# A change to a kernel

A Trainium2 kernel in raw Bass. Each change is traced through the code before it is run; then its result is given, and at the end why.

## The inputs

From the reference program:

~~~python
kernel_name = 'mk_metaformer_d1_conv_nchw256_r4_01f3b1'
~~~

The reference program's inputs, by name, type and shape:

~~~text
x: float32 [8, 64, 32, 32]
L0_conv_Wqkv: float32 [192, 64]
L0_conv_bqkv: float32 [192]
L0_conv_Wout: float32 [64, 64]
L0_conv_bout: float32 [64]
L0_ffn_Wr: float32 [64, 8]
L0_ffn_br: float32 [8]
L0_ffn_W1: float32 [8, 64, 128]
L0_ffn_b1: float32 [8, 128]
L0_ffn_W2: float32 [8, 128, 64]
L0_ffn_b2: float32 [8, 64]
L0_ffn_gamma: float32 [64]
L0_ffn_beta: float32 [64]
~~~

## The kernel

This version passes the check below. Parts that the changes do not touch are left out, as marked.

~~~python
from contextlib import ExitStack
import concourse.bass as bass
from concourse import mybir
from concourse.alu_op_type import AluOpType as ALU
F32 = mybir.dt.float32
F16 = mybir.dt.float16
BF16 = mybir.dt.bfloat16
U32 = mybir.dt.uint32
ACT = mybir.ActivationFunctionType
AX_X = mybir.AxisListType.X
P = 128
B, C, N = 8, 64, 1024
NP = B // 2
CH = N // P
G2 = 2 * CH
HALF = N // 2
HEADS = 8
D = C // HEADS
E, F = 8, 128
TOP = 2
CAPACITY = float(-(-(B * N * 5 // 4) // E))
EPS_C, EPS_T = 1e-6, 1e-5
S_U, S_W = 16.0, 64.0
_COLS = [("wT", 3 * C + E), ("wvT", C), ("woT", C), ("bk", C), ("b2T", E), ("b1T", E), ("br", E),
         ("bq", 1), ("bv", 1), ("bout", 1), ("gamma", 1), ("beta", 1)]
_CONS = [("ident", P), ("cen2", P), ("cend", P), ("mean2", 32), ("mask", C)]
_CONB = [("sel", CH * P), ("identb", P), ("cenr", C)]
def offsets(cols):
    at, out = 0, {}
    for name, n in cols:
        out[name] = (at, at + n)
        at += n
    return out, at
OFF_W, W_COLS = offsets(_COLS)
OFF_C, C_COLS = offsets(_CONS)
OFF_B, B_COLS = offsets(_CONB)
def build_program(nc, x_tok, x_cha, small, w12, consts, constb, out):
    with ExitStack() as ctx:
        def sb(name, shape, dt=F32):
            return ctx.enter_context(nc.sbuf_tensor(name, shape, dt))
        def sem(name):
            return ctx.enter_context(nc.semaphore(name))
# ... lines 43 to 45 left out
        w12_sb = sb("w12_sb", [P, E * F])
        XT = sb("XT", [P, NP, N])
        X = sb("X", [P, NP, N])
        T = sb("T", [P, NP, N])
        UT = sb("UT", [P, NP, CH, P + 2])
        U = sb("U", [P, NP, N])
        SQ = sb("SQ", [P, 2, N])
        UF = sb("UF", [P, NP, N])
        HI = sb("HI", [P, NP, N], F16)
        LO = sb("LO", [P, NP, N], F16)
        ST = sb("ST", [P, B, N], F16)
        H = sb("H", [P, 2, 2, N])
        ZS, V, OUT = U, XT, XT
# ... lines 59 to 61 left out
        w1hl = sb("w1hl", [P, E, 2, F], F16)
        w2c = sb("w2c", [P, E * C])
        b2c = sb("b2c", [P, E])
        bst = sb("bst", [P, 2, 2 * G2, 6])
        cmp1 = sb("cmp1", [P, 2, 4, 2 * G2])
        rt1 = sb("rt1", [P, 2, 2 * G2])
# ... lines 68 to 74 left out
        A = sb("A", [P, 2, 2, C])
# ... lines 76 to 78 left out
        RW = sb("RW", [P, 2, HALF])
        cmp2 = sb("cmp2", [P, 2, 4, 2 * G2])
        seed = sb("seed", [P, 2 * G2], U32)
        nwt = sb("nwt", [P, 3, 2 * G2])
# ... lines 83 to 87 left out
        RR = sb("RR", [3 * G2, 2, P], BF16)
# ... lines 89 to 102 left out
        c2 = sb("c2", [P, NP])
        def w(name, p0=0, p1=P):
            a, b = OFF_W[name]
            return wsm[p0:p1, a:b]
        def cf(name, p0=0, p1=P):
            a, b = OFF_C[name]
            return cst[p0:p1, a:b]
        def cb(name, p0=0, p1=P):
            a, b = OFF_B[name]
            return cstb[p0:p1, a:b]
        def moments_of(bank):
            return bank.rearrange("p (s h q r) -> p s h q r", s=2, h=2, r=32)[:, :, :, :, 0:2]
        def by_half(ap):
            return ap.rearrange("p (q h b) -> p h q b", h=2, b=2)
        WQ, WK, WR = slice(0, C), slice(C, 2 * C), slice(3 * C, 3 * C + E)
        pA = ctx.enter_context(nc.psum_tensor("pA", [P, N], F32))
        pB = ctx.enter_context(nc.psum_tensor("pB", [P, N], F32))
        pC = ctx.enter_context(nc.psum_tensor("pC", [P, N], F32))
        pS = ctx.enter_context(nc.psum_tensor("pS", [P, HALF], F32))
        pM = ctx.enter_context(nc.psum_tensor("pM", [P, HALF], F32))
        ut, rb, cv = pA, pC, pC
        h_ps, y_ps, rb3 = [pA, pB], pC, pS
        G1 = P + 2
        small_bank = [pS, pB]
        def pair_view(ap):
            return ap.rearrange("p (l c) -> p l c", l=2)
# ... lines 129 to 133 left out
        ps_w2 = pB[:, HALF:N]
# ... lines 135 to 137 left out
        s_cst, s_cstb, s_wsm, s_w12 = sem("s_cst"), sem("s_cstb"), sem("s_wsm"), sem("s_w12")
# ... lines 139 to 143 left out
        names = ("ones clear onesm wrb sw wcp wcv gram gs tb u p1 p1s s_ps sms exs a_sb b1 b1s mt mts cbs conv t sq row rw mom "
                 "v1 v2 pow1 pow2 red2 r3 rt rr rb uf hi lo w1p w1h w1l w2p w2v lg rexp1 rexp2 rexp3 rx1 rx2 rx3 wkd top "
                 "g1 g2 c2d mm1 gelu mm2 zs sq3 row3 rw3 mom3 red3 pow3 s3 rt3 rr3 rb3 vv fin tbeta dve pool").split()
        s = {n: sem("s_" + n) for n in names}
        block = ctx.enter_context(nc.Block())
        def scale_tokens(engine, queue, p):
            g, l = p // 2, p % 2
            queue.wait_ge(s["pow1"], g + 1)
            queue.wait_ge(s["ones"], 1)
            engine.tensor_tensor(
                UT[:, p, :, 1:P + 1].rearrange("p j (b c) -> p j b c", b=2),
                XT[:, p, :].rearrange("p (j b c) -> p j b c", b=2, c=C),
                rt1[:, g, l * G2:(l + 1) * G2].rearrange("p (j b) -> p j b", b=2).unsqueeze(3)
                .broadcast_to([P, CH, 2, C]), ALU.mult).then_inc(s_ut[p], 1)
        @block.sync
        def _(sp):
            for p in range(NP):
                sp.dma_start(XT[:, p, :], x_tok[:, p, :]).then_inc(s_xt[p], 16)
            for p in range(NP):
                sp.dma_start(X[:, p, :], x_cha[:, p, :]).then_inc(s_x[p], 16)
            sp.dma_start(w12_sb[:, :], w12).then_inc(s_w12, 16)
            for p in range(NP):
                for half, src, done in ((0, HI, s["hi"]), (1, LO, s["lo"])):
                    sp.wait_ge(done, p + 1)
                    for b in range(2):
                        sp.dma_start(ST[half * C:(half + 1) * C, 2 * p + b, :],
                                     src[b * C:(b + 1) * C, p, :]).then_inc(s_st[p], 16)
            for p in range(NP):
                for h in range(2):
                    cols = slice(h * HALF, (h + 1) * HALF)
                    sp.wait_ge(s["fin"], 2 * p + h + 1)
                    sp.dma_start(out[:, p, cols], OUT[:, p, cols]).then_inc(s_out[p], 16)
            for p in range(NP):
                sp.wait_ge(s_out[p], 32)
        @block.scalar
        def _(act):
            act.dma_start(wsm[:, :], small).then_inc(s_wsm, 16)
            act.dma_start(cst[:, :], consts).then_inc(s_cst, 16)
            act.dma_start(cstb[:, :], constb).then_inc(s_cstb, 16)
            def evac_gram(g):
                act.wait_ge(s["gram"], g + 1)
                nc.scalar.copy(Gs[:, g, :], ps_g[g]).then_inc(s["gs"], 1)
            def evac_u(p):
                act.wait_ge(s["tb"], p + 1)
                nc.scalar.copy(U[:, p, :], ut[:, :]).then_inc(s["u"], 1)
            def softmax_exp(g):
                act.wait_ge(s["sms"], g + 1)
                for l in range(2):
                    last = nc.scalar.activation(Ex[:, g, l, :], sm[:, g, l, :], ACT.Exp, bias=nmx[:, g, l:l + 1],
                                                accum_out=ssum[:, g, 0, l:l + 1])
                last.then_inc(s["exs"], 1)
            def evac_b1(g):
                act.wait_ge(s["b1"], g + 1)
                nc.scalar.copy(B1s[:, g, :, :], ps_b1[g]).then_inc(s["b1s"], 1)
            def evac_mt(g):
                act.wait_ge(s["mt"], g + 1)
                act.wait_ge(s["clear"], 1)
                for b in range(2):
                    rows = slice(b * C, (b + 1) * C)
                    last = nc.scalar.copy(MTs[rows, 2 * g:2 * g + 2, rows], ps_mt[g][rows, :, :])
                last.then_inc(s["mts"], 1)
            def square_t(p):
                act.wait_ge(s["t"], 2 * p + 2)
                if p >= 2:
                    act.wait_ge(s["row"], p - 1)
                nc.scalar.activation(SQ[:, p % 2, :], T[:, p, :], ACT.Square).then_inc(s["sq"], 1)
            def evac_rows(p):
                act.wait_ge(s["row"], p + 1)
                if p >= 2:
                    act.wait_ge(s["mom"], p - 1)
                nc.scalar.copy(RW[:, p % 2, :], pM[:, :]).then_inc(s["rw"], 1)
            def round_hi(p):
                act.wait_ge(s["uf"], p + 1)
                nc.scalar.copy(HI[:, p, :], UF[:, p, :]).then_inc(s["hi"], 1)
            act.wait_ge(s["wcp"], 1)
            nc.scalar.mul(wTc[:, WQ], pS[:, 0:C], D ** -0.5)
            nc.scalar.copy(wTc[:, C:3 * C + E], pS[:, C:3 * C + E])
            nc.scalar.mul(bqs[:, :], w("bq"), D ** -0.5)
            nc.scalar.copy(b2c[:, :], pS[:, 260:260 + E])
            nc.scalar.copy(wvc[:, :], pS[:, 300:300 + C]).then_inc(s["wcv"], 1)
            evac_gram(0)
            evac_u(0)
            evac_u(1)
            softmax_exp(0)
            evac_b1(0)
            evac_mt(0)
            evac_gram(1)
            evac_u(2)
            square_t(0)
            evac_u(3)
            square_t(1)
            softmax_exp(1)
            evac_rows(0)
            evac_b1(1)
            evac_mt(1)
            evac_rows(1)
            act.wait_ge(s["w1p"], 1)
            nc.scalar.mul(w1hl[:, :, 0, :], pA[:, :].rearrange("p (e f) -> p e f", e=E), S_W).then_inc(s["w1h"], 1)
            square_t(2)
            square_t(3)
            evac_rows(2)
            evac_rows(3)
            act.wait_ge(s["w2p"], 1)
            nc.scalar.copy(w2c[:, :], ps_w2).then_inc(s["w2v"], 1)
            for p in range(NP):
                round_hi(p)
            for n, src, dst in ((1, rout[:, 1, :], rout[:, 2, :]), (2, rx[:, 0, :], rx[:, 1, :]),
                                (3, rsm[:, 6, :], rsm[:, 7, :])):
                act.wait_ge(s[f"rx{n}"], 1)
                nc.scalar.activation(dst, src, ACT.Exp).then_inc(s[f"rexp{n}"], 1)
            def gelu(p, k, b):
                step = TOP * p + k
                act.wait_ge(s["mm1"], 2 * step + b + 1)
                if step >= 2:
                    act.wait_ge(s["mm2"], step - 1)
                nc.scalar.activation(H[:, step % 2, b, :], h_ps[b][:, :], ACT.Gelu,
                                     bias=b1g[:, p % 2, b, k:k + 1],
                                     scale=1.0 / (S_U * S_W)).then_inc(s["gelu"], 1)
            def square_z(p):
                act.wait_ge(s["zs"], p + 1)
                if p >= 2:
                    act.wait_ge(s["row3"], p - 1)
                nc.scalar.activation(SQ[:, p % 2, :], ZS[:, p, :], ACT.Square).then_inc(s["sq3"], 1)
            def evac_rows3(p):
                act.wait_ge(s["row3"], p + 1)
                if p >= 2:
                    act.wait_ge(s["mom3"], p - 1)
                nc.scalar.copy(RW[:, p % 2, 0:HALF // 2], pM[:, 0:HALF // 2]).then_inc(s["rw3"], 1)
            def add_beta(p):
                nc.scalar.activation(T[:, p, :], T[:, p, :], ACT.Identity, bias=w("beta")).then_inc(s["tbeta"], 1)
            for step in range(TOP * NP):
                p, k = step // TOP, step % TOP
                if k == 0 and p >= 2:
                    evac_rows3(p - 2)
                act.wait_ge(s["g1"], 2 * (step + 1))
                gelu(p, k, 0)
                gelu(p, k, 1)
                if k == 1 and p >= 1:
                    square_z(p - 1)
                if k == 0:
                    add_beta(p)
            evac_rows3(NP - 2)
            square_z(NP - 1)
            evac_rows3(NP - 1)
        @block.gpsimd
        def _(pool):
            count = [0]
            def link(ins):
                count[0] += 1
                ins.then_inc(s["pool"], 1)
                pool.wait_ge(s["pool"], count[0])
            nc.gpsimd.memset(UT[:, :, :, 0:P + 2:P + 1], 1.0).then_inc(s["ones"], 1)
            nc.gpsimd.memset(MTs[:, :, :], 0.0).then_inc(s["clear"], 1)
            def split3(b, n, src, done):
                to = slice(b, b + n)
                link(nc.gpsimd.tensor_copy(R3[:, to, 0, :], src))
                link(nc.gpsimd.tensor_tensor(rd[:, to, 0, :], src, R3[:, to, 0, :], ALU.subtract))
                link(nc.gpsimd.tensor_copy(R3[:, to, 1, :], rd[:, to, 0, :]))
                link(nc.gpsimd.tensor_tensor(rd[:, to, 1, :], rd[:, to, 0, :], R3[:, to, 1, :], ALU.subtract))
                nc.gpsimd.tensor_copy(R3[:, to, 2, :], rd[:, to, 1, :]).then_inc(done, 1)
            def scale1(p):
                scale_tokens(nc.gpsimd, pool, p)
            def low(p):
                pool.wait_ge(s["uf"], p + 1)
                pool.wait_ge(s["hi"], p + 1)
                nc.gpsimd.tensor_tensor(LO[:, p, :], UF[:, p, :], HI[:, p, :],
                                        ALU.subtract).then_inc(s["lo"], 1)
            def split_group(g):
                pool.wait_ge(s["pow2"], g + 1)
                if g >= 1:
                    pool.wait_ge(s["rt"], g)
                split3(0, 2, r2[:, 2 * g:2 * g + 2, :], s["r3"])
            def gather_w1(p):
                if p >= 2:
                    pool.wait_ge(s["mm1"], 2 * TOP * (p - 1))
                    pool.wait_ge(s["gelu"], 2 * TOP * (p - 1))
                regs = []
                for k in range(TOP):
# ... lines 322 to 330 left out
            def gather_w2(p, regs):
                if p >= 2:
                    pool.wait_ge(s["mm2"], TOP * (p - 1))
                    pool.wait_ge(s["c2d"], p - 1)
                for k in range(TOP):
                    for b in range(2):
                        e, wrep = regs[2 * k + b], wk[:, 2 * p + b, k:k + 1]
                        nc.gpsimd.tensor_tensor(b2g[:, p % 2, b, k:k + 1], b2c[:, bass.ds(e, 1)], wrep, ALU.mult)
                        nc.gpsimd.tensor_tensor(w2g[:, p % 2, b, k, :], w2c[:, bass.ds(e * C, C)],
                                                wrep.broadcast_to([P, C]), ALU.mult).then_inc(s["g2"], 1)
            nc.gpsimd.memset(ones_m[:, :], 1.0).then_inc(s["onesm"], 1)
            nc.gpsimd.memset(wrbd[:, :], 0.0).then_inc(s["onesm"], 1)
# ... lines 343 to 353 left out
            low(1)
            pool.wait_ge(s["w1l"], 1)
            pool.wait_ge(s["w2v"], 1)
            pool.wait_ge(s["top"], 1)
            regs = gather_w1(0)
# ... lines 359 to 373 left out
        def _(dve):
            count = [0]
            def link(ins, between=None):
                count[0] += 1
                ins.then_inc(s["dve"], 1)
                if between:
                    between()
                dve.wait_ge(s["dve"], count[0])
            def rsqrt(v, y, t, q, out, done, between=None):
                link(nc.vector.tensor_scalar(q, v.bitcast(U32), 1, None, ALU.logical_shift_right), between)
                link(nc.vector.tensor_scalar(y.bitcast(U32), q, -1.0, float(0x5F3759DF), ALU.mult, ALU.add), between)
                for n in range(3):
                    link(nc.vector.scalar_tensor_tensor(out=t, in0=y, scalar=-0.5, in1=y, op0=ALU.mult,
                                                        op1=ALU.mult), between)
                    link(nc.vector.tensor_tensor(t, t, v, ALU.mult), between)
                    to = out if n == 2 else y
                    ins = nc.vector.scalar_tensor_tensor(out=to, in0=t, scalar=1.5, in1=y, op0=ALU.add, op1=ALU.mult)
                    if n == 2:
                        ins.then_inc(done, 1)
                    else:
                        link(ins, between)
            def token_stats(i):
                p, g = i // G2, i % G2
                if g == 0:
                    dve.wait_ge(s_xt[p], 16)
                return nc.vector.bn_stats(bst[:, p // 2, i % (2 * G2), :], XT[:, p, g * C:(g + 1) * C])
            done_stats, last_stats = [0], [None]
            def more_stats():
                for _ in range(1):
                    if done_stats[0] < B * CH:
                        last_stats[0] = token_stats(done_stats[0])
                        done_stats[0] += 1
            def variance1(g, between=None):
                me, ve, mo, vo = (bst[:, g, :, i] for i in (1, 2, 4, 5))
                nc.vector.tensor_tensor(cmp1[:, g, 1, :], ve, vo, ALU.add)
                link(nc.vector.tensor_tensor(cmp1[:, g, 0, :], me, mo, ALU.subtract), between)
                link(nc.vector.tensor_tensor(cmp1[:, g, 2, :], cmp1[:, g, 0, :], cmp1[:, g, 0, :], ALU.mult), between)
                link(nc.vector.scalar_tensor_tensor(out=cmp1[:, g, 1, :], in0=cmp1[:, g, 2, :], scalar=C / 4.0,
                                                    in1=cmp1[:, g, 1, :], op0=ALU.mult, op1=ALU.add), between)
                link(nc.vector.tensor_scalar(cmp1[:, g, 3, :], cmp1[:, g, 1, :], 1.0 / C, EPS_C, ALU.mult,
                                             ALU.add), between)
            def scale1(p):
                scale_tokens(nc.vector, dve, p)
            def att_p1(g):
                dve.wait_ge(s["p1"], g + 1)
                bk = w("bk").unsqueeze(1).broadcast_to([P, 2, C])
                link(nc.vector.scalar_tensor_tensor(out=vbs[:, g, 0, :, :], in0=bk, scalar=float(N), in1=ps_vb[g],
                                                    op0=ALU.mult, op1=ALU.add))
                for l in range(2):
                    last = nc.vector.scalar_tensor_tensor(
                        out=p1s[:, g, l, :], in0=w("bk"), scalar=Gs[:, g, l * G1:l * G1 + 1], in1=ps_p1[g][:, l, :],
                        op0=ALU.mult, op1=ALU.add)
                last.then_inc(s["p1s"], 1)
                link(nc.vector.scalar_tensor_tensor(out=vbs[:, g, 1, :, :], in0=vbs[:, g, 0, :, :],
                                                    scalar=bqs[:, 0:1],
                                                    in1=cf("mask").unsqueeze(1).broadcast_to([P, 2, C]),
                                                    op0=ALU.mult, op1=ALU.add))
            def att_scores(g):
                dve.wait_ge(s["s_ps"], g + 1)
                link(nc.vector.tensor_tensor(sm[:, g, :, :], vbs[:, g, 1, :, :], ps_s[g], ALU.add))
                nc.vector.tensor_reduce(nmx[:, g, :], sm[:, g, :, :], AX_X, ALU.max, negate=True).then_inc(s["sms"], 1)
            def att_probs(g):
                dve.wait_ge(s["exs"], g + 1)
                link(nc.vector.reciprocal(ssum[:, g, 1, :], ssum[:, g, 0, :]))
                nc.vector.tensor_tensor(A[:, g, :, :], Ex[:, g, :, :],
                                        ssum[:, g, 1, :].unsqueeze(2).broadcast_to([P, 2, C]),
                                        ALU.mult).then_inc(s["a_sb"], 1)
            def att_bias(g):
                dve.wait_ge(s["mts"], g + 1)
                nc.vector.tensor_tensor(cbs[:, 2 * g:2 * g + 2], w("bout").broadcast_to([P, 2]), ps_cb[g],
                                        ALU.add).then_inc(s["cbs"], 1)
            def residual1(p):
                dve.wait_ge(s["cbs"], p // 2 + 1)
                dve.wait_ge(s_x[p], 16)
                for h in range(2):
                    cols = slice(h * HALF, (h + 1) * HALF)
                    dve.wait_ge(s["conv"], 2 * p + h + 1)
                    nc.vector.scalar_tensor_tensor(out=T[:, p, cols], in0=cv[:, cols], scalar=cbs[:, p:p + 1],
                                                   in1=X[:, p, cols], op0=ALU.add, op1=ALU.add).then_inc(s["t"], 1)
            def read_moments(p):
                dve.wait_ge(s["mom"], p + 1)
                g, cols = p // 2, slice(p % 2 * G2, (p % 2 + 1) * G2)
                pm = moments_of(pM)
                nc.vector.tensor_scalar(by_half(cmp2[:, g, 0, cols]), pm[:, 0], 1.0 / S_U, None, ALU.mult)
                nc.vector.tensor_scalar(by_half(cmp2[:, g, 1, cols]), pm[:, 1], 1.0 / S_U ** 2, EPS_T / S_U ** 2,
                                        ALU.mult, ALU.add).then_inc(s["red2"], 1)
            def rstd2(g):
                dve.wait_ge(s["red2"], 2 * (g + 1))
                link(nc.vector.tensor_tensor(cmp2[:, g, 2, :], cmp2[:, g, 0, :], cmp2[:, g, 0, :], ALU.mult))
                link(nc.vector.tensor_tensor(cmp2[:, g, 3, :], cmp2[:, g, 1, :], cmp2[:, g, 2, :], ALU.subtract))
                if g >= 1:
                    dve.wait_ge(s["pow2"], g)
                rsqrt(cmp2[:, g, 3, :], nwt[:, 0, :], nwt[:, 1, :], seed[:, :],
                      r2[:, 2 * g:2 * g + 2, :].rearrange("p l g -> p (l g)"), s["pow2"])
            def rows2(g):
                dve.wait_ge(s["rt"], g + 1)
                if g >= 1:
                    dve.wait_ge(s["rb"], 2 * g)
                nc.vector.tensor_copy(RR[:, :, :].rearrange("p l n -> p (l n)"), ps_rt2).then_inc(s["rr"], 1)
            def normal2(p):
                dve.wait_ge(s["rb"], p + 1)
                nc.vector.scalar_tensor_tensor(out=UF[:, p, :], in0=T[:, p, :], scalar=1.0, in1=rb[:, :],
                                               op0=ALU.mult, op1=ALU.mult,
                                               accum_out=su[:, p:p + 1]).then_inc(s["uf"], 1)
            for i in range(2 * G2):
                last = token_stats(i)
                done_stats[0] += 1
            link(last)
            variance1(0, more_stats)
            rsqrt(cmp1[:, 0, 3, :], nwt[:, 0, :], nwt[:, 1, :], seed[:, :], rt1[:, 0, :], s["pow1"], more_stats)
            scale1(0)
            while done_stats[0] < B * CH:
                more_stats()
            link(last_stats[0])
            hooks = [0]
            def attention_hook():
                hooks[0] += 1
                if hooks[0] == 6:
                    att_p1(0)
            variance1(1, attention_hook)
            rsqrt(cmp1[:, 1, 3, :], nwt[:, 0, :], nwt[:, 1, :], seed[:, :], rt1[:, 1, :], s["pow1"], attention_hook)
            scale1(2)
            att_scores(0)
            att_probs(0)
            att_bias(0)
            residual1(0)
            residual1(1)
            att_p1(1)
            att_scores(1)
            att_probs(1)
            read_moments(0)
            att_bias(1)
            residual1(2)
            residual1(3)
            read_moments(1)
            dve.wait_ge(s["w1p"], 1)
            dve.wait_ge(s["w1h"], 1)
            nc.vector.scalar_tensor_tensor(out=w1hl[:, :, 1, :], in0=pA[:, :].rearrange("p (e f) -> p e f", e=E),
                                           scalar=S_W, in1=w1hl[:, :, 0, :], op0=ALU.mult,
                                           op1=ALU.subtract).then_inc(s["w1l"], 1)
            rstd2(0)
            read_moments(2)
            rows2(0)
            normal2(0)
            read_moments(3)
            rstd2(1)
            normal2(1)
            rows2(1)
            normal2(2)
            normal2(3)
            def be(ap):
                return ap.rearrange("p (b e) -> p b e", e=E)
            def over_e(ap):
                return ap.unsqueeze(2).broadcast_to([P, B, E])
            dve.wait_ge(s["uf"], NP)
            dve.wait_ge(s["wrb"], 2)
            nc.vector.tensor_tensor(sw[:, :].rearrange("p (l e) -> p l e", l=NP),
                                    wrbd[:, :].unsqueeze(1).broadcast_to([P, NP, 2 * E]),
                                    su[:, :].unsqueeze(2).broadcast_to([P, NP, 2 * E]), ALU.mult).then_inc(s["sw"], 1)
            dve.wait_ge(s["lg"], 1)
            link(nc.vector.scalar_tensor_tensor(out=be(rout[:, 0, :]), in0=be(ps_lg), scalar=1.0 / (S_U * N),
# ... lines 535 to 537 left out
            nc.vector.tensor_tensor(be(rout[:, 1, :]), be(rout[:, 0, :]), over_e(rsm[:, 0, :]),
                                    ALU.subtract).then_inc(s["rx1"], 1)
            dve.wait_ge(s["rexp1"], 1)
            link(nc.vector.reduce_sum(rsm[:, 1, :], be(rout[:, 2, :]), AX_X))
# ... lines 542 to 552 left out
            nc.vector.tensor_tensor(be(rx[:, 0, 0:B * E]), be(rout[:, 3, :]),
                                    m8[:, :, 0:1].broadcast_to([P, B, E]), ALU.subtract).then_inc(s["rx2"], 1)
            for i in range(B):
                last = nc.vector.max_index(i8[:, i, :], m8[:, i, :], rout[:, 3, i * E:(i + 1) * E])
# ... lines 557 to 559 left out
            link(nc.vector.reciprocal(rsm[:, 1, :], rsm[:, 0, :]))
            link(nc.vector.tensor_scalar(rsm[:, 2, :], rx[:, 1, B * E:], 1.0, None, ALU.subtract))
            nc.vector.tensor_tensor(rsm[:, 6, :], rsm[:, 2, :], rsm[:, 1, :], ALU.mult).then_inc(s["rx3"], 1)
            dve.wait_ge(s["rexp3"], 1)
            link(nc.vector.tensor_scalar(rsm[:, 3, :], rsm[:, 7, :], 1.0, None, ALU.add))
            link(nc.vector.reciprocal(wk[:, :, 0], rsm[:, 3, :]))
            nc.vector.tensor_tensor(wk[:, :, 1], wk[:, :, 0], rsm[:, 7, :], ALU.mult).then_inc(s["wkd"], 1)
            def bias2(p):
                dve.wait_ge(s["g2"], 2 * TOP * (p + 1))
                for b in range(2):
                    rows = slice(b * C, (b + 1) * C)
                    last = nc.vector.tensor_tensor(c2[rows, p:p + 1], b2g[rows, p % 2, b, 0:1],
                                                   b2g[rows, p % 2, b, 1:2], ALU.add)
                last.then_inc(s["c2d"], 1)
            def evac_z(p):
                dve.wait_ge(s["mm2"], TOP * (p + 1))
                dve.wait_ge(s["c2d"], p + 1)
                nc.vector.tensor_scalar(ZS[:, p, :], y_ps[:, :], c2[:, p:p + 1], None, ALU.add).then_inc(s["zs"], 1)
            def rstd3(p):
                dve.wait_ge(s["mom3"], p + 1)
                pm = moments_of(pM)
                nc.vector.tensor_scalar(by_half(v3[:, p, :]), pm[:, 0], EPS_T, None, ALU.add).then_inc(s["red3"], 1)
                dve.wait_ge(s["red3"], p + 1)
                if p == 0:
                    dve.wait_ge(s["pow2"], 2)
                else:
                    dve.wait_ge(s["pow3"], p)
                rsqrt(v3[:, p, :], nwt[:, 0, 0:G2], nwt[:, 1, 0:G2], seed[:, 0:G2], r3[:, p, :], s["pow3"])
            def rows3(p):
                dve.wait_ge(s["rt3"], p + 1)
                if p >= 2:
                    dve.wait_ge(s["rb3"], 2 * (p - 1))
                nc.vector.tensor_copy(RR[:, p % 2, :], ps_rt3).then_inc(s["rr3"], 1)
            def scale_z(p, h):
                dve.wait_ge(s["rb3"], 2 * p + h + 1)
                cols = slice(h * HALF, (h + 1) * HALF)
                nc.vector.tensor_tensor(V[:, p, cols], ZS[:, p, cols], rb3[:, :], ALU.mult).then_inc(s["vv"], 1)
            def finish(p, h):
                dve.wait_ge(s["vv"], 2 * p + h + 1)
                dve.wait_ge(s["tbeta"], p + 1)
                cols = slice(h * HALF, (h + 1) * HALF)
                nc.vector.scalar_tensor_tensor(out=OUT[:, p, cols], in0=V[:, p, cols], scalar=w("gamma"),
                                               in1=T[:, p, cols], op0=ALU.mult, op1=ALU.add).then_inc(s["fin"], 1)
            bias2(0)
            bias2(1)
            for p in range(NP):
                evac_z(p)
                if p >= 1:
                    rows3(p - 1)
                    scale_z(p - 1, 0)
                rstd3(p)
                if p >= 1:
                    scale_z(p - 1, 1)
                    finish(p - 1, 0)
                    finish(p - 1, 1)
                if p + 2 < NP:
                    bias2(p + 2)
            rows3(NP - 1)
            for h in range(2):
                scale_z(NP - 1, h)
                finish(NP - 1, h)
        @block.tensor
        def _(pe):
            mm = nc.tensor.matmul
            def half(ap, b):
                return ap[b * C:(b + 1) * C]
            def gram(p):
                g, l = p // 2, p % 2
                pe.wait_ge(s["ones"], 1)
                pe.wait_ge(s_ut[p], 1)
                for j in range(CH):
                    last = mm(ps_g[g][:, l * G1:(l + 1) * G1], UT[:, p, j, 1:P + 1], UT[:, p, j, :],
                              start=(j == 0), stop=(j == CH - 1))
                if l:
                    last.then_inc(s["gram"], 1)
            def transpose_u(p):
# ... lines 636 to 640 left out
                last.then_inc(s["tb"], 1)
            def att_p1(g):
                pe.wait_ge(s["gs"], g + 1)
                for l in range(2):
                    for b in range(2):
                        c0 = l * G1 + 1 + b * C
                        mm(half(ps_p1[g][:, l, :], b), half(Gs[:, g, c0:c0 + C], b), half(wTc[:, WK], b),
                           start=True, stop=True)
                        last = mm(half(ps_vb[g][:, l, :], b), half(Gs[:, g, l * G1:l * G1 + 1], b).broadcast_to([C, C]),
                                  half(wTc[:, WK], b), start=True, stop=True)
                last.then_inc(s["p1"], 1)
# ... lines 652 to 658 left out
            def att_b1(g):
                pe.wait_ge(s["a_sb"], g + 1)
                for l in range(2):
                    for b in range(2):
                        last = mm(half(ps_b1[g][:, l, :], b), half(A[:, g, l, :], b), half(w("woT"), b),
                                  start=True, stop=True)
                last.then_inc(s["b1"], 1)
            def att_mt(g):
                pe.wait_ge(s["b1s"], g + 1)
                for l in range(2):
                    for b in range(2):
                        mm(half(ps_mt[g][:, l, :], b), half(wvc[:, :], b), half(B1s[:, g, l, :], b),
                           start=True, stop=True)
                        last = mm(half(ps_cb[g][:, l:l + 1], b), half(B1s[:, g, l, :], b), half(w("bv"), b),
                                  start=True, stop=True)
                last.then_inc(s["mt"], 1)
            def conv(p):
                pe.wait_ge(s["mts"], p // 2 + 1)
                pe.wait_ge(s["u"], p + 1)
                for h in range(2):
                    if p >= 1:
                        pe.wait_ge(s["t"], 2 * p + h - 1)
                    cols = slice(h * HALF, (h + 1) * HALF)
                    mm(cv[:, cols], MTs[:, p, :], U[:, p, cols], start=True, stop=True).then_inc(s["conv"], 1)
            def moment_rows(srcs, done):
                for k, src in enumerate(srcs):
                    for q in range(4):
                        last = mm(pM[32 * q:32 * (q + 1), k * 256:(k + 1) * 256], cf("mean2"),
                                  src[:, q * 256:(q + 1) * 256], start=True, stop=True)
                last.then_inc(done, 1)
            def moment_columns(n, rw, done):
                for k in range(n):
                    last = nc.tensor.transpose(pM[:, k * P:(k + 1) * P], rw[:, k * P:(k + 1) * P], cf("ident"))
                last.then_inc(done, 1)
            def rows2(p):
                pe.wait_ge(s["t"], 2 * p + 2)
                pe.wait_ge(s["sq"], p + 1)
                if p >= 1:
                    pe.wait_ge(s["red2"], p)
                moment_rows([T[:, p, :], SQ[:, p % 2, :]], s["row"])
            def columns2(p):
                pe.wait_ge(s["rw"], p + 1)
                moment_columns(4, RW[:, p % 2, :], s["mom"])
            def turn(dst, l):
                return nc.tensor.transpose(dst, R3[:, l, :, :].rearrange("p k g -> p (k g)"), cb("identb"))
            def turn2(g):
                pe.wait_ge(s["r3"], g + 1)
                pe.wait_ge(s["cbs"], 2)
                if g >= 1:
                    pe.wait_ge(s["rr"], g)
                for l in range(2):
                    last = turn(ps_rt2[:, l * P:(l + 1) * P], l)
                last.then_inc(s["rt"], 1)
            def spread(dst, j0, n, p):
                for k in range(n):
                    j = j0 + k
                    last = mm(dst[:, k * P:(k + 1) * P], cb("sel")[0:3 * G2, j * P:(j + 1) * P],
                              RR[:, p % 2, :], start=True, stop=True)
                return last
            def spread2(p):
                pe.wait_ge(s["rr"], p // 2 + 1)
                if p == 0:
                    pe.wait_ge(s["t"], 2 * NP)
                else:
                    pe.wait_ge(s["uf"], p)
                spread(rb, 0, CH, p).then_inc(s["rb"], 1)
            def spread3(p, h):
                pe.wait_ge(s["rr3"], p + 1)
                if 2 * p + h >= 1:
                    pe.wait_ge(s["vv"], 2 * p + h)
                spread(rb3, h * CH // 2, CH // 2, p).then_inc(s["rb3"], 1)
            pe.wait_ge(s_wsm, 16)
            pe.wait_ge(s_cst, 16)
            mm(pS[:, 0:3 * C + E], cf("cen2"), w("wT"), start=True, stop=True)
            mm(pS[:, 260:260 + E], cf("cen2"), w("b2T"), start=True, stop=True)
            for b in range(2):
                last = mm(half(pS[:, 300:300 + C], b), half(w("wvT"), b), half(cf("cend"), b)[:, 0:C],
                          start=True, stop=True)
            last.then_inc(s["wcp"], 1)
            pe.wait_ge(s["wcv"], 1)
            pe.wait_ge(s_cstb, 16)
            gram(0)
            gram(1)
            transpose_u(0)
            transpose_u(1)
            att_p1(0)
            att_s(0)
            gram(2)
            att_b1(0)
# ... lines 748 to 752 left out
            transpose_u(3)
            att_p1(1)
            att_s(1)
            rows2(0)
            att_b1(1)
            columns2(0)
            att_mt(1)
            conv(2)
            rows2(1)
            columns2(1)
            pe.wait_ge(s_w12, 16)
            pe.wait_ge(s["u"], NP)
            for h in range(2):
                last = mm(pA[:, h * HALF:(h + 1) * HALF], cf("cend", 0, C), w12_sb[0:C, h * HALF:(h + 1) * HALF],
                          start=True, stop=True)
            last.then_inc(s["w1p"], 1)
            conv(3)
            rows2(2)
            columns2(2)
            for e in range(E):
                last = mm(ps_w2[:, e * C:(e + 1) * C], w12_sb[C:P, e * F:(e + 1) * F], cf("cend", C, P)[:, 0:C],
                          start=True, stop=True)
            last.then_inc(s["w2p"], 1)
            turn2(0)
            spread2(0)
            rows2(3)
            columns2(3)
            spread2(1)
            turn2(1)
            spread2(2)
            spread2(3)
            pe.wait_ge(s["sw"], 1)
            pe.wait_ge(s["onesm"], 1)
            mm(ps_lg, ones_m[:, :], sw[:, :], start=True, stop=True).then_inc(s["lg"], 1)
            def up(step):
                p, k = step // TOP, step % TOP
                if k == 0:
                    pe.wait_ge(s_st[p], 64)
                for b in range(2):
                    pe.wait_ge(s["g1"], 2 * step + b + 1)
                    if step >= 1:
                        pe.wait_ge(s["gelu"], 2 * (step - 1) + b + 1)
                    for a in range(2):
                        for h in range(2):
                            cols = slice(h * HALF, (h + 1) * HALF)
                            last = mm(h_ps[b][:, cols], w1g[:, p % 2, b, k, a, :], ST[:, 2 * p + b, cols],
                                      start=(a == 0), stop=(a == 1))
                    last.then_inc(s["mm1"], 1)
            def down(step):
                p, k = step // TOP, step % TOP
                if k == 0:
                    if p >= 1:
                        pe.wait_ge(s["zs"], p)
                    for h in range(2):
                        cols = slice(h * HALF, (h + 1) * HALF)
                        for b in range(2):
                            mm(half(y_ps[:, cols], b), cb("cenr"), ST[:, 2 * p + b, cols], start=True, stop=False)
                pe.wait_ge(s["gelu"], 2 * (step + 1))
                pe.wait_ge(s["g2"], 2 * (step + 1))
                for h in range(2):
                    cols = slice(h * HALF, (h + 1) * HALF)
                    for b in range(2):
                        last = mm(half(y_ps[:, cols], b), w2g[:, p % 2, b, k, :], H[:, step % 2, b, cols],
                                  start=False, stop=(k == TOP - 1))
                last.then_inc(s["mm2"], 1)
            def rows3(p):
                pe.wait_ge(s["sq3"], p + 1)
                if p >= 1:
                    pe.wait_ge(s["red3"], p)
                moment_rows([SQ[:, p % 2, :]], s["row3"])
            def columns3(p):
                pe.wait_ge(s["rw3"], p + 1)
                moment_columns(2, RW[:, p % 2, :], s["mom3"])
            def turn3(p):
                pe.wait_ge(s["s3"], p + 1)
                if p >= 1:
                    pe.wait_ge(s["vv"], 2 * p)
                turn(ps_rt3, p % 2).then_inc(s["rt3"], 1)
            for step in range(TOP * NP + 5):
                p, odd = step // TOP, step % TOP
                if step < TOP * NP:
                    up(step)
                if not odd and 0 <= p - 2 < NP:
                    columns3(p - 2)
                if not odd and p - 3 >= 0:
                    spread3(p - 3, 0)
                if 1 <= step <= TOP * NP:
                    down(step - 1)
                if odd and p - 2 >= 0:
                    turn3(p - 2)
                if odd and 0 <= p - 1 < NP:
                    rows3(p - 1)
                if not odd and p - 3 >= 0:
                    spread3(p - 3, 1)
def kernel(x, L0_conv_Wqkv, L0_conv_bqkv, L0_conv_Wout, L0_conv_bout, L0_ffn_Wr, L0_ffn_br, L0_ffn_W1, L0_ffn_b1,
           L0_ffn_W2, L0_ffn_b2, L0_ffn_gamma, L0_ffn_beta):
    import ml_dtypes
    import numpy as np
    import concourse.bacc as bacc
    from concourse.bass_utils import run_bass_kernel_spmd
    def twice(a):
        a = np.asarray(a)
        return np.concatenate([a, a], axis=0)
    def rows(a):
        return np.broadcast_to(np.asarray(a)[None, :], (P, a.shape[0]))
    wqkv, bqkv, wout = np.asarray(L0_conv_Wqkv), np.asarray(L0_conv_bqkv), np.asarray(L0_conv_Wout)
    parts = {
        "wT": twice(np.concatenate([wqkv.T, np.asarray(L0_ffn_Wr)], axis=1)),
        "wvT": twice(wqkv[2 * C:].T), "woT": twice(wout.T.reshape(D, HEADS, C).transpose(1, 0, 2).reshape(C, C)), "bk": rows(bqkv[C:2 * C]),
        "b2T": twice(np.asarray(L0_ffn_b2).T), "b1T": np.asarray(L0_ffn_b1).T, "br": rows(L0_ffn_br),
        "bq": twice(bqkv[:C, None]), "bv": twice(bqkv[2 * C:, None]),
        "bout": twice(np.asarray(L0_conv_bout)[:, None]), "gamma": twice(np.asarray(L0_ffn_gamma)[:, None]),
        "beta": twice(np.asarray(L0_ffn_beta)[:, None]),
    }
    small = np.ascontiguousarray(np.concatenate([parts[n] for n, _ in _COLS], axis=1))
    w12 = np.ascontiguousarray(np.concatenate(
        [np.asarray(L0_ffn_W1).transpose(1, 0, 2).reshape(C, E * F),
         np.asarray(L0_ffn_W2).transpose(2, 0, 1).reshape(C, E * F)], axis=0))
    x_tok = np.ascontiguousarray(np.asarray(x).reshape(NP, 2, C, CH, P).transpose(4, 0, 3, 1, 2).reshape(P, NP, N))
    x_cha = np.ascontiguousarray(np.asarray(x).reshape(NP, P, N).transpose(1, 0, 2))
    eye = np.eye(C, dtype=np.float32)
    cen = eye - np.float32(1.0 / C)
    zero = np.zeros((C, C), np.float32)
    head = np.arange(P)[:, None] % C // D
    cons = {
        "ident": np.eye(P, dtype=np.float32), "cen2": np.block([[cen, zero], [zero, cen]]),
        "cend": np.block([[cen, cen], [cen, cen]]),
        "mean2": (np.arange(P)[:, None] // C == np.arange(32)[None, :]).astype(np.float32) / np.float32(C),
        "mask": np.where(head == np.arange(C)[None, :] // D, 0.0, -1e30).astype(np.float32),
    }
    consts = np.ascontiguousarray(np.concatenate([cons[n] for n, _ in _CONS], axis=1))
    sel = np.zeros((P, CH, P), np.float32)
    for k in range(3):
        for j in range(CH):
            for b in range(2):
                sel[k * G2 + 2 * j + b, j, b * C:(b + 1) * C] = 1.0
    conb = {"sel": sel.reshape(P, CH * P), "identb": np.eye(P, dtype=np.float32),
            "cenr": np.concatenate([cen, cen], axis=0) / np.float32(S_U)}
    constb = np.ascontiguousarray(np.concatenate([conb[n] for n, _ in _CONB], axis=1).astype(ml_dtypes.bfloat16))
    nc = bacc.Bacc("TRN2", target_bir_lowering=False, num_devices=1)
    arrays = {"x_tok_dram": x_tok, "x_cha_dram": x_cha, "small_dram": small, "w12_dram": w12, "consts_dram": consts, "constb_dram": constb}
    args = [nc.dram_tensor(n, a.shape, mybir.dt.from_np(a.dtype), kind="ExternalInput").ap()
            for n, a in arrays.items()]
    args.append(nc.dram_tensor("out_dram", (P, NP, N), F32, kind="ExternalOutput").ap())
    build_program(nc, *args)
    r = run_bass_kernel_spmd(nc, [arrays], core_ids=[0])
    got = np.asarray(r.results[0]["out_dram"])
    return np.ascontiguousarray(got.transpose(1, 0, 2)).reshape(B, C, 32, 32)
~~~

## The check

Each version is built for the chip and then run in the instruction-level simulator with its race detector on. The run must end, and the outputs must be finite and agree with the reference within bounds. A version can fail by a data race, a semaphore race, a deadlock, NaN or inf, wrong values, a read of memory that it has not written, or a refusal by the build. The simulator fills memory that was never written with NaN and refuses most reads of bytes that still belong to an earlier tile.

## Change 1, to the kernel above

~~~diff
--- before.py
+++ after.py
@@ -161,7 +161,6 @@
                 sp.dma_start(XT[:, p, :], x_tok[:, p, :]).then_inc(s_xt[p], 16)
             for p in range(NP):
                 sp.dma_start(X[:, p, :], x_cha[:, p, :]).then_inc(s_x[p], 16)
-            sp.dma_start(w12_sb[:, :], w12).then_inc(s_w12, 16)
             for p in range(NP):
                 for half, src, done in ((0, HI, s["hi"]), (1, LO, s["lo"])):
                     sp.wait_ge(done, p + 1)
@@ -179,6 +178,7 @@
         def _(act):
             act.dma_start(wsm[:, :], small).then_inc(s_wsm, 16)
             act.dma_start(cst[:, :], consts).then_inc(s_cst, 16)
+            act.dma_start(w12_sb[:, :], w12).then_inc(s_w12, 16)
             act.dma_start(cstb[:, :], constb).then_inc(s_cstb, 16)
             def evac_gram(g):
                 act.wait_ge(s["gram"], g + 1)
@@ -221,6 +221,10 @@
             nc.scalar.mul(bqs[:, :], w("bq"), D ** -0.5)
             nc.scalar.copy(b2c[:, :], pS[:, 260:260 + E])
             nc.scalar.copy(wvc[:, :], pS[:, 300:300 + C]).then_inc(s["wcv"], 1)
+            act.wait_ge(s["w1p"], 1)
+            nc.scalar.mul(w1hl[:, :, 0, :], pC[:, :].rearrange("p (e f) -> p e f", e=E), S_W).then_inc(s["w1h"], 1)
+            act.wait_ge(s["w2p"], 1)
+            nc.scalar.copy(w2c[:, :], ps_w2).then_inc(s["w2v"], 1)
             evac_gram(0)
             evac_u(0)
             evac_u(1)
@@ -237,14 +241,10 @@
             evac_b1(1)
             evac_mt(1)
             evac_rows(1)
-            act.wait_ge(s["w1p"], 1)
-            nc.scalar.mul(w1hl[:, :, 0, :], pA[:, :].rearrange("p (e f) -> p e f", e=E), S_W).then_inc(s["w1h"], 1)
             square_t(2)
             square_t(3)
             evac_rows(2)
             evac_rows(3)
-            act.wait_ge(s["w2p"], 1)
-            nc.scalar.copy(w2c[:, :], ps_w2).then_inc(s["w2v"], 1)
             for p in range(NP):
                 round_hi(p)
             for n, src, dst in ((1, rout[:, 1, :], rout[:, 2, :]), (2, rx[:, 0, :], rx[:, 1, :]),
@@ -260,10 +260,16 @@
                                      bias=b1g[:, p % 2, b, k:k + 1],
                                      scale=1.0 / (S_U * S_W)).then_inc(s["gelu"], 1)
             def square_z(p):
-                act.wait_ge(s["zs"], p + 1)
+                act.wait_ge(s["mm2"], TOP * (p + 1))
+                act.wait_ge(s["c2d"], p + 1)
                 if p >= 2:
                     act.wait_ge(s["row3"], p - 1)
-                nc.scalar.activation(SQ[:, p % 2, :], ZS[:, p, :], ACT.Square).then_inc(s["sq3"], 1)
+                for n, h in enumerate((1, 0)):
+                    if n:
+                        act.wait_ge(s["zs"], 2 * p + 1)
+                    cols = slice(h * HALF, (h + 1) * HALF)
+                    nc.scalar.activation(SQ[:, p % 2, cols], y_ps[:, cols], ACT.Square,
+                                         bias=c2[:, p:p + 1]).then_inc(s["sq3"], 1)
             def evac_rows3(p):
                 act.wait_ge(s["row3"], p + 1)
                 if p >= 2:
@@ -273,16 +279,15 @@
                 nc.scalar.activation(T[:, p, :], T[:, p, :], ACT.Identity, bias=w("beta")).then_inc(s["tbeta"], 1)
             for step in range(TOP * NP):
                 p, k = step // TOP, step % TOP
-                if k == 0 and p >= 2:
-                    evac_rows3(p - 2)
+                if k == 1 and p >= 1:
+                    square_z(p - 1)
                 act.wait_ge(s["g1"], 2 * (step + 1))
                 gelu(p, k, 0)
+                if k == 1 and p >= 1:
+                    evac_rows3(p - 1)
                 gelu(p, k, 1)
-                if k == 1 and p >= 1:
-                    square_z(p - 1)
                 if k == 0:
                     add_beta(p)
-            evac_rows3(NP - 2)
             square_z(NP - 1)
             evac_rows3(NP - 1)
         @block.gpsimd
@@ -485,15 +490,16 @@
             while done_stats[0] < B * CH:
                 more_stats()
             link(last_stats[0])
-            hooks = [0]
-            def attention_hook():
-                hooks[0] += 1
-                if hooks[0] == 6:
-                    att_p1(0)
-            variance1(1, attention_hook)
-            rsqrt(cmp1[:, 1, 3, :], nwt[:, 0, :], nwt[:, 1, :], seed[:, :], rt1[:, 1, :], s["pow1"], attention_hook)
+            variance1(1)
+            rsqrt(cmp1[:, 1, 3, :], nwt[:, 0, :], nwt[:, 1, :], seed[:, :], rt1[:, 1, :], s["pow1"])
             scale1(2)
+            att_p1(0)
             att_scores(0)
+            dve.wait_ge(s["w1p"], 1)
+            dve.wait_ge(s["w1h"], 1)
+            nc.vector.scalar_tensor_tensor(out=w1hl[:, :, 1, :], in0=pC[:, :].rearrange("p (e f) -> p e f", e=E),
+                                           scalar=S_W, in1=w1hl[:, :, 0, :], op0=ALU.mult,
+                                           op1=ALU.subtract).then_inc(s["w1l"], 1)
             att_probs(0)
             att_bias(0)
             residual1(0)
@@ -506,11 +512,6 @@
             residual1(2)
             residual1(3)
             read_moments(1)
-            dve.wait_ge(s["w1p"], 1)
-            dve.wait_ge(s["w1h"], 1)
-            nc.vector.scalar_tensor_tensor(out=w1hl[:, :, 1, :], in0=pA[:, :].rearrange("p (e f) -> p e f", e=E),
-                                           scalar=S_W, in1=w1hl[:, :, 0, :], op0=ALU.mult,
-                                           op1=ALU.subtract).then_inc(s["w1l"], 1)
             rstd2(0)
             read_moments(2)
             rows2(0)
@@ -571,10 +572,15 @@
                     last = nc.vector.tensor_tensor(c2[rows, p:p + 1], b2g[rows, p % 2, b, 0:1],
                                                    b2g[rows, p % 2, b, 1:2], ALU.add)
                 last.then_inc(s["c2d"], 1)
+                dve.wait_ge(s["c2d"], p + 1)
             def evac_z(p):
                 dve.wait_ge(s["mm2"], TOP * (p + 1))
-                dve.wait_ge(s["c2d"], p + 1)
-                nc.vector.tensor_scalar(ZS[:, p, :], y_ps[:, :], c2[:, p:p + 1], None, ALU.add).then_inc(s["zs"], 1)
+                for h in range(2):
+                    if h:
+                        dve.wait_ge(s["sq3"], 2 * p + 1)
+                    cols = slice(h * HALF, (h + 1) * HALF)
+                    nc.vector.tensor_scalar(ZS[:, p, cols], y_ps[:, cols], c2[:, p:p + 1], None,
+                                            ALU.add).then_inc(s["zs"], 1)
             def rstd3(p):
                 dve.wait_ge(s["mom3"], p + 1)
                 pm = moments_of(pM)
@@ -605,16 +611,15 @@
             for p in range(NP):
                 evac_z(p)
                 if p >= 1:
-                    rows3(p - 1)
                     scale_z(p - 1, 0)
+                    scale_z(p - 1, 1)
                 rstd3(p)
                 if p >= 1:
-                    scale_z(p - 1, 1)
                     finish(p - 1, 0)
                     finish(p - 1, 1)
+                rows3(p)
                 if p + 2 < NP:
                     bias2(p + 2)
-            rows3(NP - 1)
             for h in range(2):
                 scale_z(NP - 1, h)
                 finish(NP - 1, h)
@@ -675,6 +680,8 @@
             def conv(p):
                 pe.wait_ge(s["mts"], p // 2 + 1)
                 pe.wait_ge(s["u"], p + 1)
+                if p == 0:
+                    pe.wait_ge(s["w1l"], 1)
                 for h in range(2):
                     if p >= 1:
                         pe.wait_ge(s["t"], 2 * p + h - 1)
@@ -735,6 +742,15 @@
                 last = mm(half(pS[:, 300:300 + C], b), half(w("wvT"), b), half(cf("cend"), b)[:, 0:C],
                           start=True, stop=True)
             last.then_inc(s["wcp"], 1)
+            pe.wait_ge(s_w12, 16)
+            for h in range(2):
+                last = mm(pC[:, h * HALF:(h + 1) * HALF], cf("cend", 0, C), w12_sb[0:C, h * HALF:(h + 1) * HALF],
+                          start=True, stop=True)
+            last.then_inc(s["w1p"], 1)
+            for e in range(E):
+                last = mm(ps_w2[:, e * C:(e + 1) * C], w12_sb[C:P, e * F:(e + 1) * F], cf("cend", C, P)[:, 0:C],
+                          start=True, stop=True)
+            last.then_inc(s["w2p"], 1)
             pe.wait_ge(s["wcv"], 1)
             pe.wait_ge(s_cstb, 16)
             gram(0)
@@ -760,19 +776,9 @@
             conv(2)
             rows2(1)
             columns2(1)
-            pe.wait_ge(s_w12, 16)
-            pe.wait_ge(s["u"], NP)
-            for h in range(2):
-                last = mm(pA[:, h * HALF:(h + 1) * HALF], cf("cend", 0, C), w12_sb[0:C, h * HALF:(h + 1) * HALF],
-                          start=True, stop=True)
-            last.then_inc(s["w1p"], 1)
             conv(3)
             rows2(2)
             columns2(2)
-            for e in range(E):
-                last = mm(ps_w2[:, e * C:(e + 1) * C], w12_sb[C:P, e * F:(e + 1) * F], cf("cend", C, P)[:, 0:C],
-                          start=True, stop=True)
-            last.then_inc(s["w2p"], 1)
             turn2(0)
             spread2(0)
             rows2(3)
@@ -798,11 +804,12 @@
                             last = mm(h_ps[b][:, cols], w1g[:, p % 2, b, k, a, :], ST[:, 2 * p + b, cols],
                                       start=(a == 0), stop=(a == 1))
                     last.then_inc(s["mm1"], 1)
-            def down(step):
+            def down(step, between=None):
                 p, k = step // TOP, step % TOP
                 if k == 0:
                     if p >= 1:
-                        pe.wait_ge(s["zs"], p)
+                        pe.wait_ge(s["zs"], 2 * p)
+                        pe.wait_ge(s["sq3"], 2 * p)
                     for h in range(2):
                         cols = slice(h * HALF, (h + 1) * HALF)
                         for b in range(2):
@@ -814,9 +821,11 @@
                     for b in range(2):
                         last = mm(half(y_ps[:, cols], b), w2g[:, p % 2, b, k, :], H[:, step % 2, b, cols],
                                   start=False, stop=(k == TOP - 1))
+                    if h == 0 and between:
+                        between()
                 last.then_inc(s["mm2"], 1)
             def rows3(p):
-                pe.wait_ge(s["sq3"], p + 1)
+                pe.wait_ge(s["sq3"], 2 * p + 2)
                 if p >= 1:
                     pe.wait_ge(s["red3"], p)
                 moment_rows([SQ[:, p % 2, :]], s["row3"])
@@ -828,22 +837,24 @@
                 if p >= 1:
                     pe.wait_ge(s["vv"], 2 * p)
                 turn(ps_rt3, p % 2).then_inc(s["rt3"], 1)
-            for step in range(TOP * NP + 5):
-                p, odd = step // TOP, step % TOP
+            for step in range(TOP * NP + 4):
+                q, odd = (step - 5) // TOP, step % TOP
                 if step < TOP * NP:
                     up(step)
-                if not odd and 0 <= p - 2 < NP:
-                    columns3(p - 2)
-                if not odd and p - 3 >= 0:
-                    spread3(p - 3, 0)
+                if odd and q >= 0:
+                    spread3(q, 0)
+                if odd and 0 <= q + 1 < NP:
+                    rows3(q + 1)
                 if 1 <= step <= TOP * NP:
-                    down(step - 1)
-                if odd and p - 2 >= 0:
-                    turn3(p - 2)
-                if odd and 0 <= p - 1 < NP:
-                    rows3(p - 1)
-                if not odd and p - 3 >= 0:
-                    spread3(p - 3, 1)
+                    down(step - 1, (lambda: spread3(q, 1)) if odd and q >= 0 else None)
+                elif odd and q >= 0:
+                    spread3(q, 1)
+                if odd and 0 <= q + 1 < NP:
+                    columns3(q + 1)
+                if not odd and 0 <= (step - 4) // TOP < NP:
+                    turn3((step - 4) // TOP)
+            spread3(NP - 1, 0)
+            spread3(NP - 1, 1)
 def kernel(x, L0_conv_Wqkv, L0_conv_bqkv, L0_conv_Wout, L0_conv_bout, L0_ffn_Wr, L0_ffn_br, L0_ffn_W1, L0_ffn_b1,
            L0_ffn_W2, L0_ffn_b2, L0_ffn_gamma, L0_ffn_beta):
     import ml_dtypes
~~~

### Trace

1. Hunks in order.
- sp and act queues: the `w12_sb` DMA moves from SP to ACT, between `cst` and `cstb`; semaphore `s_w12`.
- ACT prologue: `w1hl[..0..]` now comes from `pC` (was `pA`) and `w2c` from `ps_w2`, both right after `wcv`; semaphores `w1p w1h w2p w2v`. The later copies are removed.
- `square_z`: reads `y_ps` (pC) in halves 1 then 0 with bias `c2`, and `sq3` counts 2 per p.
- ACT loop: `square_z(p-1)` goes before gelu, `evac_rows3(p-1)` between the two gelus.
- DVE: the hook is gone, `att_p1(0)` follows `scale1(2)`, and `w1l` from pC follows `att_scores(0)`.
- `bias2` waits on its own `c2d`; `evac_z` works in halves, `zs` counts 2 per p.
- DVE tail order: both `scale_z(p-1)`, `rstd3(p)`, finishes, `rows3(p)`.
- PE: `conv(0)` waits `w1l`; w1/w2 matmuls are early, w1 in pC.
- `down` takes `between`; its waits and those of `rows3` are rescaled.
- PE tail loop: re-indexed with `q = (step - 5) // TOP`, `range(TOP * NP + 4)`, then two trailing `spread3(NP-1, ...)`.

2. Early weights. Does each reader see its data? PE waits `s_wsm`, `s_cst`, `s_w12` 16 before the w1 and w2 matmuls, so `cend` and `w12_sb` have landed. ACT waits `w1p` 1, then `w2p` 1. PE issues both before waiting `wcv`, and ACT increments `wcv` before those waits, so no cycle forms. Two w1 matmuls of 512 fp32 columns fill pC's two banks exactly.

3. Does something overwrite pC before DVE reads it? The next printed pC writer is `conv(0)`, now behind `pe.wait_ge(s["w1l"], 1)`. DVE reaches w1l after `att_scores(0)`, which needs `s_ps` 1. PE gets there through `att_p1(0)` and att_s(0), before conv(0). The inside of att_s is left out. `ps_g`, `ps_p1` and their kind are also defined on lines left out, so their banks are not judged.

4. `ps_w2` is `pB[:, HALF:N]`. Its ACT read precedes `evac_gram(0)` in ACT's queue. PE's `att_p1(0)` waits `gs` 1, and gram(2) comes later. The Trainium skill's TensorE page gives ACT as strict FIFO, so the first printed g=1 work on PE follows that read. pA lost `wait_ge(s["u"], NP)` along with its w1 use; `up(0)` follows `conv(3)`, which waits `u` 4, so the last `evac_u` is covered.

5. `att_p1(0)` on DVE: does moving it stall PE? PE's att_s(0) sits before gram(2), while DVE's path to att_p1(0) needs `pow1` (its own) and `ones`, neither of which comes from a later PE instruction. `vbs` dependencies stay inside `link`. No cycle.

6. `square_z` against `evac_z`, p = 0: ACT reads `y_ps[:, 512:1024]` (bank 1 of pC) as DVE reads `0:512` (bank 0). ACT waits `zs` 1 before bank 0; DVE waits `sq3` 1 before bank 1. For p = 3 the values are `zs` 7 and `sq3` 7. The engines never share a bank, and each one's first half needs only `mm2` and `c2`. PE's next write waits `zs` 2p and `sq3` 2p, so both halves by both readers are finished. `c2` is ordered for ACT by `c2d` and for DVE by the wait added in `bias2`.

7. PE tail, first trips. Step 3: up(3), q = -1, rows3(0) waits `sq3` 2, down(2), columns3(0) waits `rw3` 1. ACT supplies that after gelu(3,0), which needs `mm1` 7 from up(3) and `mm2` 2 from step 2. Step 4: up(4), down(3), turn3(0). DVE then passes rows3(0), giving `rr3` 1. The pool lines for the split are partly left out; the printed waits of `gather_w2(3)` (`mm2` 4, `c2d` 2) are met by down(3) and bias2(1).

8. Middle trip, step 5: q = 0. spread3(0,0) gives `rb3` 1; rows3(1) waits `sq3` 4 and `red3` 1; down(4) waits `zs` 4 and `sq3` 4. Between its halves, spread3(0,1) waits `vv` 1, and DVE supplies that from scale_z(0,0). Then columns3(1) waits `rw3` 2. Step 7 repeats this with q = 1: `vv` 2, then 3. This part advances.

9. Last trips. `range(TOP * NP + 4)` is range(12), so steps run 0 to 11.
- Step 8: down(7), turn3(2).
- Step 9: q = 2, spread3(2,0), rows3(3), spread3(2,1) through the `elif`, columns3(3).
- Step 10: turn3(3).
- Step 11: q = (11 - 5) // 2 = 3. `if odd and q >= 0: spread3(q, 0)` issues spread3(3,0), and the `elif` issues spread3(3,1).
The lines after the loop issue `spread3(NP - 1, 0)` and `spread3(NP - 1, 1)`. With NP = 4, these are p = 3 a second time. Are the repeats held back by any wait?

10. Values: the first spread3(3,0) waits `rr3` 4 and `vv` 6, raising `rb3` to 7. DVE's scale_z(3,0) waits `rb3` 7, reads pS, and gives `vv` 7. The first spread3(3,1) waits `vv` 7 and raises `rb3` to 8. DVE's scale_z(3,1) waits `rb3` 8 and reads `rb3[:,:]`, all 512 columns of pS; only its completion makes `vv` 8.

11. The repeated spread3(3,0) waits `rr3` 4 and `pe.wait_ge(s["vv"], 2 * p + h)` = 6, both already met. It writes the same pS columns 0:512, starting right behind the first spread3(3,1). The repeated spread3(3,1) waits only `rr3` 4 and `vv` 7, also met. Neither waits `vv` 8, and no DVE line waits `rb3` 9 or 10. The write and the scale_z(3,1) read of pS are unordered. The Trainium skill's PSUM page says a TensorE write and a VectorE read in the same bank and quadrant at once raise a collision.

12. Could PE order alone close it? PE's in-order matmuls order its own writes but not DVE's read. DVE's finish(3,0) lies before scale_z(3,1), making the read later and the overlap with j = 0..3 values more likely. Nothing follows on PE to bring in `vv` 8.

13. Forecast: the early weight move and the half-by-half evacuation hold on the printed lines, and no deadlock appears since the repeated waits are already satisfied. The fault is the duplicated spread3(3, ·), which rewrites pS with no order against scale_z(3,1). Wrong values in the last half of p = 3 are possible too, but the unordered pair exists on every schedule, so a data race on pS should be reported first.

Verdict before the run: it fails with a data race (chance of passing: 3 in 100).

### Result

The version failed with a data race.

~~~text
PsumBankConflict: PSUM bank conflict (core 0): DVE READ(pS) and the earlier PE WRITE(pS) both use PSUM bank 6, partitions 0-31, and nothing orders them: the earlier instruction is PE instruction #399 and engine DVE is only synchronized with PE instructions through #391.
Prior Instruction I-2021 :  PE Matmult out=[dt.float32@pS_set+384:[[512, 128], [1, 128]]] in=[dt.bfloat16@RR_set+128:[[256, 48], [1, 128]], dt.bfloat16@cstb_set+896:[[1216, 48], [1, 128]]] start_tensor_calc=True stop_tensor_calc=True tile_size=(64, 128) tile_position=(0, 0)  update:S[s_rb3]++1
Current Instruction I-1451 : DVE TensorTensor wait:S[s_rb3]>=8 out=[dt.float32@XT_set+3584:[[4096, 128], [1, 512]]] in=[dt.float32@U_set+3584:[[4096, 128], [1, 512]], dt.float32@pS_set:[[512, 128], [1, 512]]] op=AluOpType.mult  update:S[s_vv]++1
~~~

## Trying a fix

Steps 9 to 11 found it. The DVE read waiting `s_rb3` 8 is scale_z(3,1), ordered through PE #391; PE #399 is eight matmuls later, ending the repeated spread3(3,1). Each spread must be issued once, so the two trailing calls, the duplicates, go.

~~~diff
--- before.py
+++ after.py
@@ -854,6 +854,4 @@
                 if not odd and 0 <= (step - 4) // TOP < NP:
                     turn3((step - 4) // TOP)
-            spread3(NP - 1, 0)
-            spread3(NP - 1, 1)
 def kernel(x, L0_conv_Wqkv, L0_conv_bqkv, L0_conv_Wout, L0_conv_bout, L0_ffn_Wr, L0_ffn_br, L0_ffn_W1, L0_ffn_b1,
            L0_ffn_W2, L0_ffn_b2, L0_ffn_gamma, L0_ffn_beta):
~~~

Step 11 still issues both halves for p = 3, so `rb3` ends at 8, the highest value DVE awaits, and nothing on PE writes pS after scale_z(3,1) may start. `rt3` 4 comes from turn3(3) at step 10, and DVE's rows3(3) then gives `rr3` 4, so the last trip does not block. Only scale_z(3,1) and finish(3,1) remained past the reported point; the residual risk is a value mismatch the race hid, which the half-wise squares and evacuations make unlikely. Chance of passing: 94 in 100.

The patched version passed the check.

The run confirms that each half issued once in the loop is enough, and no second fault showed in the simulator; the patched version was not run on a chip. The patch cures the fault and gives up nothing of the change. `range(TOP * NP + 3)` with the trailing calls kept would serve too. "must be issued once" is too strong: a repeat waiting for `vv` 8 would be ordered. "Only scale_z(3,1) and finish(3,1) remained" omits SP's last output DMA, which waits for `fin` 8.

## Why change 1 failed

The deciding rule, from the message, is that a PE write and a DVE read of one PSUM bank and quadrant must be ordered. Before the change, `range(TOP * NP + 5)` ended at step 12, which issued both halves for p = 3, and no call followed the loop. The Trainium skill's PSUM page adds that colliding reads mostly get wrong data. The repeated first half also puts h = 0 factors into pS, so the result on a chip could be wrong (not run).

The trace in hindsight. The forecast was right, and steps 9 to 11 decided it. One clause is too broad: step 6 says that each first half needs only `mm2` and `c2`, but for p ≥ 2 `square_z` also waits for `row3` at p − 1, which an earlier `rows3` supplies, so its conclusion stands. The result confirms the pair in step 11. The wrong values that the forecast calls possible would come from the same overlap, and the patched version has no such repeat. Its pass also bears out, for the simulator, the early w1/w2 placement of steps 2 to 4 and the half-by-half evacuation of step 6, though no run tested either alone. Steps 3, 4 and 7 touch left-out lines: the `ps_g` and `ps_p1` banks, att_s, the call of `conv(0)`, and the pool split.

To carry over. When a software-pipelined loop is re-indexed and calls are added after it, enumerate its last trips and see whether a tail call repeats one. For any repeat, check whether its wait covers the last reader of the buffer or only an earlier one.
